# A change to a kernel

A Trainium2 kernel in raw Bass for eight cores. Each change is traced through the code before it is run; then its result is given, and at the end why.

## The inputs

From the reference program:

~~~python
kernel_name = 'mk_sandwich_d1_jaxref_1024_9f6f2f'
~~~

The reference program's inputs, by name, type and shape, before any split over the cores:

~~~text
L0_attn_x: float32 [8, 2048, 1024]
L0_attn_ln1_w: float32 [1024]
L0_attn_ln1_b: float32 [1024]
L0_attn_Wqk: float32 [256, 1024]
L0_attn_bqk: float32 [256]
L0_attn_Wv: float32 [2048, 1024]
L0_attn_bv: float32 [2048]
L0_attn_Wg: float32 [2048, 1024]
L0_attn_bg: float32 [2048]
L0_attn_Wo: float32 [1024, 2048]
L0_attn_bo: float32 [1024]
L0_attn_ln2_w: float32 [1024]
L0_attn_ln2_b: float32 [1024]
L0_attn_gamma: float32 [4, 256]
L0_attn_beta: float32 [4, 256]
L0_attn_pos_emb: float32 [65]
L0_ffn_W_fc: float32 [4096, 1024]
L0_ffn_b_fc: float32 [4096]
L0_ffn_A_fc: float32 [16, 1024]
L0_ffn_B_fc: float32 [4096, 16]
L0_ffn_W_proj: float32 [1024, 4096]
L0_ffn_b_proj: float32 [1024]
L0_ffn_A_proj: float32 [16, 4096]
L0_ffn_B_proj: float32 [1024, 16]
~~~

## The kernel

This version passes the check below. Parts that the changes do not touch are left out, as marked.

~~~python
import math
import numpy as np
import concourse.bass as bass
import concourse.mybir as mybir
# ... lines 5 to 10 stand in the diff
NCORES = 8
T = 2048
D = 1024
DQK = 256
E = 2048
FF = 4096
G = 64
NT = T // 128
ND = D // 128
NF = FF // 128
EPS = 1e-5
PI = math.pi
INV2PI = 1.0 / (2.0 * PI)
# ... lines 24 to 29 stand in the diff
def proj_after(o1):
    return o1 >= 4 and o1 % 3 != 0
NP1 = sum(proj_after(o) for o in range(NF))
class Count:
    def __init__(self):
        self.n = 0
    def up(self):
        self.n += 1
        return 1
def build_nc():
    nc = bass.Bass("TRN2", target_bir_lowering=False)
    dr = lambda name, shape, dt, kind: nc.dram_tensor(name, shape, dt, kind=kind).ap()
    x_h = dr("x", [T, D], F32, "ExternalInput")
    wqk_h = dr("wqk", [128, 8 * DQK], F32, "ExternalInput")
    wv_h = dr("wv", [4, 128, 8 * 512], F32, "ExternalInput")
# ... lines 45 to 47 left out
    wpj_h = dr("wpj", [NF, 128, D], F32, "ExternalInput")
    afc_h = dr("afc", [128, 8 * 32], F32, "ExternalInput")
# ... lines 50 to 69 stand in the diff
    KB = 1024
    RU = 16512
    RW = RU + 64 * KB
    RY = RW + 64 * KB
    RX = RY + 32 * KB
# ... lines 75 to 80 left out
    TAB = at("TAB", 32768, BF16, RU)
    ZX = at("ZX", 32768, BF16, RU)
    ANG = at("ANG", 16384, F32, RU)
    TABv = TAB[:, :].rearrange("p (k s c) -> p k s c", k=4, s=16)
    ANGv = ANG[:, :].rearrange("p (k s c) -> p k s c", k=4, s=8)
    TURN = ANGv[:, :, 2, :]
    RND = ANGv[:, :, 3, :]
# ... lines 88 to 91 left out
    def zx_at(t):
        i = t % 8
        o = ((i // 2) * 16 + 11 + 2 * (i % 2)) * 512
        return ZX[:, o:o + 1024]
    V = at("V", 8192, BF16, RW)
    WA = at("WA", 4096, BF16, RW + 16 * KB)
    WC = at("WC", 4096, BF16, RW + 24 * KB)
    LKT = at("LKT", 4096, BF16, RW + 32 * KB)
    WB = at("WB", 4096, BF16, RW + 40 * KB)
    LQ = at("LQ", 4096, BF16, RW + 48 * KB)
# ... lines 102 to 124 left out
    def y_at(h, c, lo, n):
        o = (h * 8 + c) * 1024 + lo
        return Y[:, o:o + n]
    QK = at("QK", 2 * 1024, BF16, RX)
    UB = at("UB", 2 * 1024, BF16, RX + 4 * KB)
    LKF = at("LKF", 1024, BF16, RX + 8 * KB)
    QQ = at("QQ", 1024, BF16, RX + 10 * KB)
    QKK = at("QKK", 1024, BF16, RX + 12 * KB)
# ... lines 133 to 137 left out
    def stg_at(n):
        return STG[:, (n % 4) * 1024:(n % 4 + 1) * 1024]
    pos = [RC]
    def const(name, cols, dt):
        size = cols * (4 if dt == F32 else 2)
        t = at(name, cols, dt, pos[0])
        pos[0] += (size + 31) // 32 * 32
        return t
    LN2W = const("LN2W", D, BF16)
    LN2B = const("LN2B", D, BF16)
    T1 = const("T1", 1024, BF16)
# ... lines 149 to 164 stand in the diff
    EPSC = const("EPSC", 1, F32)
    E16 = const("E16", 1, F32)
    NE16 = const("NE16", 1, F32)
    PSC = const("PSC", 1, F32)
    ST6 = const("ST6", 4 * 12, F32)
    MV = const("MV", 2 * 8, F32)
    VR = const("VR", 2 * 4, F32)
# ... lines 172 to 177 stand in the diff
    QS2 = const("QS2", 8, F32)
# ... lines 179 to 181 left out
    def bank(b):
        return PP[b // 2][:, (b % 2) * 512:(b % 2 + 1) * 512]
    sm = nc.alloc_semaphore
    ld_s = sm("ld_consts")
# ... lines 186 to 190 left out
    stg_s = [sm("staged%d" % i) for i in range(4)]
    wqk_s = sm("ld_wqk")
    wv_s = [sm("ld_wv%d" % i) for i in range(4)]
    wg_s = [sm("ld_wg%d" % i) for i in range(4)]
# ... lines 195 to 197 left out
    st_s = [sm("x2_stored%d" % i) for i in range(3)]
# ... lines 199 to 204 stand in the diff
    vmm_s = sm("v_mm")
    gmm_s = sm("gate_mm")
    lktmm_s = sm("lkT_mm")
    scmm_s = sm("score_mm")
# ... lines 209 to 214 left out
    t2mm_s = sm("lora2_mm")
# ... lines 216 to 221 stand in the diff
    vev_s = sm("v_out")
    gev_s = sm("gate_out")
# ... lines 224 to 228 left out
    y2ev_s = sm("y2T_out")
# ... lines 230 to 232 left out
    bpj_s = sm("bpj_scaled")
# ... lines 234 to 239 stand in the diff
    rope_s = sm("rope_done")
    lkev_s = sm("lkT_out")
    att_s = sm("att_done")
# ... lines 243 to 250 left out
    with nc.Block() as block:
        @block.sync
        def _(sp):
# ... lines 254 to 287 left out
            for n in range(4, len(order)):
# ... lines 289 to 291 left out
                src = wfc_h[i % NF] if kind == "f" else wpj_h[PORD[i]]
                sp.dma_start(out=stg_at(n), in_=src
# ... lines 294 to 299 stand in the diff
            g.memset(HPI[:, :], PI_LO / 2).then_inc(ms_s, 1)
            g.memset(EPSC[:, :], EPS).then_inc(ms_s, 1)
            for r in range(4):
# ... lines 303 to 314 stand in the diff
            g.dma_start(out=BFCT[:, :], in_=bfct_h).then_inc(lor_s, 16)
            g.wait_ge(vmm_s, 16)
            g.dma_start(out=WA[:, :], in_=wv_h[1]).then_inc(wv_s[1], 16)
            g.wait_ge(gmm_s, 16)
            g.dma_start(out=WB[:, :], in_=wg_h[2]).then_inc(wg_s[2], 16)
            g.wait_ge(att_s, 4)
            g.dma_start(out=WOX[:, 0:4096], in_=wo_h[0]).then_inc(wo_s, 16)
            g.dma_start(out=WOX[:, 4096:8192], in_=wo_h[1]).then_inc(wo_s, 16)
            g.wait_ge(gmm_s, 32)
            g.dma_start(out=WC[:, :], in_=wv_h[2]).then_inc(wv_s[2], 16)
# ... lines 325 to 369 left out
        def _(pe):
# ... lines 371 to 377 stand in the diff
                    for tt in range(4):
# ... lines 379 to 385 stand in the diff
                pe.wait_ge(lkev_s, 2 * r + 1)
                for p in range(4):
                    for c2 in range(2):
                        m = pe.matmul(bank(6)[:, p * 128:(p + 1) * 128],
                                      QKK[:, c2 * 512 + p * 128:
                                          c2 * 512 + (p + 1) * 128],
                                      QQ[:, c2 * 512 + p * 128:
                                         c2 * 512 + (p + 1) * 128],
                                      start=c2 == 0, stop=c2 == 1)
                m.then_inc(scmm_s, 1)
            def v_chunk(gr, k):
# ... lines 397 to 401 left out
                for pr in range(2):
# ... lines 403 to 413 left out
                    for q in range(2):
                        tt = 2 * pr + q
                        for c in range(ND):
                            m = pe.matmul(
                                bank(tt),
                                y_at(k // 2, c, (k % 2) * 512 + tt * 128, 128),
# ... lines 420 to 442 stand in the diff
                    pe.wait_ge(lkev_s, 8)
# ... lines 444 to 451 left out
            def attend(gr, k):
                for e in range(4):
# ... lines 454 to 468 left out
                    for p in range(4):
                        t = 4 * k + p
                        m = pe.matmul(ps[:, p * 128:(p + 1) * 128],
                                      V[:, t * 512 + e * 128:
                                        t * 512 + (e + 1) * 128],
# ... lines 474 to 499 stand in the diff
                for qc in range(2):
                    if k:
                        pe.wait_ge(gev_s, 4 * (k - 1) + 3 + qc)
                    for c in range(ND):
                        m = pe.matmul(bank(4 + qc),
                                      WQK[:, c * 256 + qc * 128:
                                          c * 256 + (qc + 1) * 128],
# ... lines 507 to 525 stand in the diff
                linkv(gr)
# ... lines 527 to 533 left out
            def z2_transpose(u):
                pe.wait_ge(z2ev_s, u + 1)
                if u:
                    pe.wait_ge(y2ev_s, u)
                for c in range(ND):
# ... lines 539 to 545 stand in the diff
                    for c in range(ND):
# ... lines 547 to 612 left out
            for t in range(NT):
# ... lines 614 to 626 left out
                for ei in range(16):
                    lhs = u_at(t // 4, ei)[:, (t % 4) * 128:(t % 4 + 1) * 128]
                    for nh in range(2):
                        m = pe.matmul(ps[:, nh * 512:(nh + 1) * 512], lhs,
# ... lines 631 to 649 stand in the diff
            for i in range(NF):
# ... lines 651 to 685 left out
                ffn2_end(ps, i)
# ... lines 687 to 702 stand in the diff
                if n >= 2:
                    a.wait_ge(rope_s, n - 1)
                if j == 0:
                    a.wait_ge(qkev_s, 2 * r + 2)
                for c2 in range(2):
                    q = (r % 2) * 1024 + c2 * 512
                    o = (n % 2) * 1024 + c2 * 512
                    a.activation(out=UB[:, o:o + 512], in_=QK[:, q:q + 512],
                                 func=ident,
                                 bias=BETT[:, 4 * c2 + hidx:4 * c2 + hidx + 1],
                                 scale=GAMT[:, 4 * c2 + hidx:
                                            4 * c2 + hidx + 1]
                                 ).then_inc(ub_s, 1)
            def v_out(gr, k):
                for tt in range(4):
                    n = 16 * gr + 4 * k + tt
                    a.wait_ge(vmm_s, n + 1)
                    t = 4 * k + tt
                    a.activation(out=V[:, t * 512:(t + 1) * 512],
                                 in_=bank(tt), func=AF.Silu
                                 ).then_inc(vev_s, 1)
            def gate_out(gr, k, e0, e1):
                for e in range(e0, e1):
                    n = 16 * gr + 4 * k + e
                    a.wait_ge(gmm_s, n + 1)
                    ei = 4 * gr + e
# ... lines 729 to 783 stand in the diff
                for m2 in range(2):
# ... lines 785 to 791 left out
                if gr < 2:
                    if gr == 0:
                        a.wait_ge(rope_s, 16)
                    for k in range(4):
                        gate_out(gr + 2, k, 0, 4)
            def ln_step(i):
# ... lines 798 to 807 stand in the diff
                                 bias=LB[:, o:o + 1], scale=LA[:, o:o + 1]
                                 ).then_inc(zev_s, 1)
                if 1 <= i <= NT:
                    u = i - 1
                    a.activation(out=OL[:, :],
                                 in_=ZT[:, (u % 2) * 1024:(u % 2 + 1) * 1024],
                                 func=ident, bias=LB[:, o + 1:o + 2],
                                 scale=LA[:, o + 1:o + 2]).then_inc(olnev_s, 1)
# ... lines 816 to 823 left out
            def y2_out(u):
                a.wait_ge(y2mm_s, u + 1)
                o = (u // 8) * 8192
                y3 = Y[:, o:o + 8192].rearrange("p (c k) -> p c k", c=8)
                a.activation(out=y3[:, :, (u % 8) * 128:(u % 8 + 1) * 128],
                             in_=PP[3][:, :].rearrange("p (c k) -> p c k", c=8),
                             func=ident).then_inc(y2ev_s, 1)
            def h_out(h, o1):
                n = h * NF + o1
                a.wait_ge(fmm_s, n + 1)
                ps = PP[(o1 + 1) % 3 if h == 0 else o1 % 3]
                a.activation(out=H[:, o1 * 1024:(o1 + 1) * 1024],
                             in_=ps[:, :], func=AF.Gelu,
                             bias=BFCC[:, o1:o1 + 1], scale=QS[:, 3:4]
                             ).then_inc(hev_s, 1)
            def lora1_out(h):
                a.wait_ge(t1mm_s, h + 1)
                a.activation(out=T1[:, :], in_=PP[3][:, :], func=ident,
                             scale=QS[:, 5:6]).then_inc(t1ev_s, 1)
            def lora2_out(h):
                a.wait_ge(t2mm_s, h + 1)
                a.activation(out=T2P[:, :], in_=PP[3][:, :], func=ident,
                             bias=E16[:, :], scale=QS2[:, 5:6]
# ... lines 847 to 856 stand in the diff
                             in_=ps[:, :], func=ident, bias=LB[:, o:o + 1],
# ... lines 858 to 879 stand in the diff
            a.activation(out=BPJ[:, :], in_=BPJF[:, :], func=ident,
                         scale=PSC[:, :]).then_inc(bpj_s, 1)
# ... lines 882 to 892 left out
        def _(v):
# ... lines 894 to 896 left out
            def stats(lo, hi, st, mv):
                v.bn_stats(out=ST6[:, st * 12:st * 12 + 6], in_=lo
                           ).then_inc(dv, k_dv.up())
                v.bn_stats(out=ST6[:, st * 12 + 6:st * 12 + 12], in_=hi
                           ).then_inc(dv, k_dv.up())
                v.wait_ge(dv, k_dv.n)
                v.bn_aggr(out=mv, in_=ST6[:, st * 12:st * 12 + 12]
                          ).then_inc(dv, k_dv.up())
            def stage_wait():
                n = staged[0]
# ... lines 907 to 920 stand in the diff
                v.tensor_scalar(out=VR[:, o:o + 4], in0=mv3[:, :, 1],
                                scalar1=1.0 + EPS, scalar2=EPS * EPS,
# ... lines 923 to 943 stand in the diff
                v.wait_ge(freq_s, 1)
                v.tensor_scalar(out=TURN, in0=RND, scalar1=FREQ[:, 0:1],
                                scalar2=INV2PI, op0=OP.mult, op1=OP.mult
                                ).then_inc(dv, k_dv.up())
                v.wait_ge(dv, k_dv.n)
                v.tensor_scalar(out=RND, in0=TURN, scalar1=MAGIC,
                                scalar2=MAGIC, op0=OP.add, op1=OP.subtract
                                ).then_inc(dv, k_dv.up())
                v.wait_ge(dv, k_dv.n)
                v.tensor_tensor(out=TURN, in0=TURN, in1=RND, op=OP.subtract
                                ).then_inc(tabr_s, 1)
                v.wait_ge(tabr_s, 1)
                v.scalar_tensor_tensor(out=RND, in0=TURN, scalar=0.25,
                                       in1=TURN, op0=OP.is_ge,
                                       op1=OP.subtract).then_inc(tabr_s, 1)
            def rope(r, j, d0, d1):
                n = 4 * r + j
                ub = UB[:, (n % 2) * 1024:(n % 2 + 1) * 1024].rearrange(
                    "p (c k) -> p c k", c=2)
                v.wait_ge(ub_s, 2 * n + 2)
                v.wait_ge(rope_s, n)
                v.tensor_mul(out=M1, in0=ub, in1=TABv[:, r, 8:10, :]
                             ).then_inc(dv, k_dv.up())
                v.tensor_mul(out=M2, in0=ub, in1=TABv[:, r, 9:11, :]
                             ).then_inc(dv, k_dv.up())
                v.wait_ge(dv, k_dv.n)
                v.tensor_sub(out=d0, in0=M1[:, 0, :], in1=M1[:, 1, :]
                             ).then_inc(dv, k_dv.up())
                v.tensor_add(out=d1, in0=M2[:, 0, :], in1=M2[:, 1, :]
                             ).then_inc(rope_s, 1)
# ... lines 974 to 1003 stand in the diff
                    ).then_inc(dv, k_dv.up())
# ... lines 1005 to 1008 left out
                ).then_inc(dv, k_dv.up())
# ... lines 1010 to 1059 left out
            def quantise(qsl, dst, done_s):
# ... lines 1061 to 1065 left out
                v.tensor_single_scalar(out=dst, in_=w, scalar=MAGIC,
                                       op=OP.subtract).then_inc(done_s, 1)
# ... lines 1068 to 1071 left out
            def quant_pj(i):
                if i == 12:
                    v.wait_ge(womm_s, NT)
                    v.wait_ge(y2mm_s, NT)
# ... lines 1076 to 1095 stand in the diff
                    "p (t s) -> p t s", s=2)
# ... lines 1097 to 1113 left out
                if i >= 2:
# ... lines 1115 to 1119 left out
                                 ).then_inc(x2_s, 1)
# ... lines 1121 to 1127 stand in the diff
                v.wait_ge(f2mm_s, t + 1)
                stats(ps[:, 0:512], ps[:, 512:1024], 0, mv)
                v.wait_ge(dv, k_dv.n)
                v.scalar_tensor_tensor(
                    out=VR[:, o:o + 1], in0=mv[:, 1:2], scalar=QS2[:, 4:5],
                    in1=EPSC[:, :], op0=OP.mult, op1=OP.add
                ).then_inc(dv, k_dv.up())
# ... lines 1135 to 1141 stand in the diff
                v.wait_ge(dv, k_dv.n)
# ... lines 1143 to 1145 left out
                ).then_inc(lnb_s, 1)
            def final_add(t):
                ou = OUT[:, (t % 2) * 1024:(t % 2 + 1) * 1024]
                v.wait_ge(ofin_s, t + 1)
                v.wait_ge(x2l_s[t % 2], 16 * (t // 2 + 1))
# ... lines 1151 to 1173 stand in the diff
# ... lines 1174 to 1183 left out
            for i in range(17):
                ln_step(i)
                if i == 1:
                    scales(1, QS2)
                    v.scalar_tensor_tensor(
                        out=PSC[:, :], in0=E16[:, :], scalar=QS2[:, 2:3],
                        in1=NE16[:, :], op0=OP.mult, op1=OP.add
                    ).then_inc(qs_s, 1)
# ... lines 1192 to 1202 stand in the diff
                quant_fc(NF + o1)
# ... lines 1204 to 1212 left out
def _prep_inputs(inputs):
    import ml_dtypes
    bf = ml_dtypes.bfloat16
    f32 = np.float32
    ct = lambda a: np.ascontiguousarray(np.asarray(a), dtype=f32)
    col = lambda a, n: ct(np.asarray(a).reshape(n, 128).T)
    def by_group(w):
        wt = np.asarray(w).T.reshape(8, 128, 4, 512)
        return ct(wt.transpose(2, 1, 0, 3).reshape(4, 128, 4096))
# ... lines 1222 to 1227 stand in the diff
    afc = np.zeros((8, 128, 32), f32)
# ... lines 1229 to 1238 left out
    common = {
# ... lines 1240 to 1245 left out
        "afc": ct(afc.transpose(1, 0, 2).reshape(128, 256)),
# ... lines 1247 to 1270 stand in the diff
def kernel(**inputs):
# ... lines 1272 to 1276 left out
~~~

## The check

Each version is built for the chip and then run in the instruction-level simulator with its race detector on. The run must end, and the outputs must be finite and agree with the reference within bounds. A version can fail by a data race, a semaphore race, a deadlock, NaN or inf, wrong values, a read of memory that it has not written, or a refusal by the build. The simulator fills memory that was never written with NaN and refuses most reads of bytes that still belong to an earlier tile.

## Change 1, to the kernel above

~~~diff
--- before.py
+++ after.py
@@ -5,6 +5,7 @@
 from concourse.bass_utils import run_bass_kernel_spmd
 F32 = mybir.dt.float32
 BF16 = mybir.dt.bfloat16
+I32 = mybir.dt.int32
 AX = mybir.AxisListType.X
 AF = mybir.ActivationFunctionType
 OP = mybir.AluOpType
@@ -24,6 +25,7 @@
 PI_LO = float(np.nextafter(np.float32(np.pi), np.float32(0.0)))
 LORA_SCALING = 2.0
 MAGIC = float(1.5 * 2 ** 23)
+RSQRT_BITS = float(0x5f3759df)
 PORD = list(range(16, 20)) + list(range(24, 32)) + list(range(16)) + \
     list(range(20, 24))
 HEAD_ORDER = (3, 0, 2, 1)
@@ -50,20 +52,12 @@
     bfct_h = dr("bfct", [128, 2048], F32, "ExternalInput")
     apj_h = dr("apj", [128, NF * 32], F32, "ExternalInput")
     bpj_h = dr("bpj", [128, D], F32, "ExternalInput")
-    bqk_h = dr("bqk", [128, 2], F32, "ExternalInput")
     bv_h = dr("bv", [2, 1024], F32, "ExternalInput")
-    bg_h = dr("bg", [128, 16], F32, "ExternalInput")
     bo_h = dr("bo", [1, D], F32, "ExternalInput")
-    bfc_h = dr("bfc", [128, NF], F32, "ExternalInput")
-    ln1w_h = dr("ln1w", [128, ND], F32, "ExternalInput")
-    ln1b_h = dr("ln1b", [128, ND], F32, "ExternalInput")
+    cols_h = dr("cols", [128, 146], F32, "ExternalInput")
     ln2w_h = dr("ln2wr", [128, D], F32, "ExternalInput")
     ln2b_h = dr("ln2br", [128, D], F32, "ExternalInput")
-    gam_h = dr("gam", [128, 8], F32, "ExternalInput")
-    bet_h = dr("bet", [128, 8], F32, "ExternalInput")
-    posb_h = dr("posb", [128, G], F32, "ExternalInput")
-    ident_h = dr("identb", [128, 128], BF16, "ExternalInput")
-    ones_h = dr("onesb", [128, 128], BF16, "ExternalInput")
+    ident_h = dr("identb", [128, 256], BF16, "ExternalInput")
     out_h = dr("out", [T, D], F32, "ExternalOutput")
     scr_q = nc.dram_tensor("scr_q", [2, 128], F32, kind="Internal").ap()
     x2_scr = nc.dram_tensor("scr_x2", [T, D], BF16, kind="Internal").ap()
@@ -149,16 +143,18 @@
     BRW = const("BRW", 1024, BF16)
     BFCT = const("BFCT", 2048, BF16)
     AFC = const("AFC", 256, BF16)
-    IDENT = const("IDENT", 128, BF16)
-    ONES = const("ONES", 128, BF16)
-    BIAS64 = const("BIAS64", G, F32)
-    GAMT = const("GAMT", 8, F32)
-    BETT = const("BETT", 8, F32)
-    BQK = const("BQK", 2, F32)
-    BGC = const("BGC", 16, F32)
-    BFCC = const("BFCC", NF, F32)
-    LN1W = const("LN1W", ND, F32)
-    LN1B = const("LN1B", ND, F32)
+    IDON = const("IDON", 256, BF16)
+    IDENT = IDON[:, 0:128]
+    ONES = IDON[:, 128:256]
+    COLS = const("COLS", 146, F32)
+    LN1W = COLS[:, 0:8]
+    LN1B = COLS[:, 8:16]
+    GAMT = COLS[:, 16:24]
+    BETT = COLS[:, 24:32]
+    BQK = COLS[:, 32:34]
+    BGC = COLS[:, 34:50]
+    BFCC = COLS[:, 50:82]
+    BIAS64 = COLS[:, 82:146]
     PIDX = const("PIDX", 1, F32)
     FREQ = const("FREQ", 1, F32)
     HPI = const("HPI", 1, F32)
@@ -172,6 +168,11 @@
     RV = const("RV", 2 * 4, F32)
     LA = const("LA", 2 * 4, F32)
     LB = const("LB", 2 * 4, F32)
+    NM = const("NM", 2 * 4, F32)
+    RY0 = const("RY0", 2 * 4, F32)
+    RT = const("RT", 2 * 4, F32)
+    RYI = RY0.bitcast(I32)
+    VRI = VR.bitcast(I32)
     MXP = const("MXP", 64, F32)
     MXC = const("MXC", 2, F32)
     QS = const("QS", 8, F32)
@@ -199,6 +200,8 @@
     x2l_s = [sm("x2_tile0"), sm("x2_tile1")]
     ot_s = [sm("out_stored0"), sm("out_stored1")]
     idx_s = sm("iotas")
+    pv = sm("pool_step")
+    rs_s = sm("rsqrt_done")
     ms_s = sm("memsets")
     yTmm_s = sm("yT_mm")
     qkmm_s = sm("qk_mm")
@@ -216,6 +219,7 @@
     f2mm_s = sm("ffn2_mm")
     freq_s = sm("freqs")
     lns_s = sm("ln_sqrt")
+    ab_s = sm("ln_bias")
     yev_s = sm("yT_out")
     tab_s = sm("sincos")
     qkev_s = sm("qk_out")
@@ -234,6 +238,7 @@
     ofin_s = sm("ffn_ln_out")
     dv = sm("dve_step")
     tabr_s = sm("angles")
+    guess_s = sm("rsqrt_guess")
     lnv_s = sm("ln_var")
     lnb_s = sm("ln_coefs")
     zdone_s = sm("z_tile")
@@ -294,6 +299,31 @@
                              ).then_inc(stg_s[n % 4], 16)
         @block.gpsimd
         def _(g):
+            k_pv = Count()
+            def rsqrt(k):
+                o = (k % 2) * 4
+                y = RY0[:, o:o + 4]
+                r = RT[:, o:o + 4]
+                g.wait_ge(guess_s, k + 1)
+                for it in range(3):
+                    if it:
+                        g.wait_ge(pv, k_pv.n)
+                    g.tensor_tensor(out=r, in0=y, in1=y, op=OP.mult
+                                    ).then_inc(pv, k_pv.up())
+                    g.wait_ge(pv, k_pv.n)
+                    g.tensor_tensor(out=r, in0=r, in1=VR[:, o:o + 4],
+                                    op=OP.mult).then_inc(pv, k_pv.up())
+                    g.wait_ge(pv, k_pv.n)
+                    g.tensor_scalar(out=r, in0=r, scalar1=-0.5, scalar2=1.5,
+                                    op0=OP.mult, op1=OP.add
+                                    ).then_inc(pv, k_pv.up())
+                    g.wait_ge(pv, k_pv.n)
+                    if it < 2:
+                        g.tensor_tensor(out=y, in0=y, in1=r, op=OP.mult
+                                        ).then_inc(pv, k_pv.up())
+                    else:
+                        g.tensor_tensor(out=RV[:, o:o + 4], in0=y, in1=r,
+                                        op=OP.mult).then_inc(rs_s, 1)
             g.iota(PIDX[:, :], [[1, 1]], channel_multiplier=1,
                    allow_small_or_imprecise_dtypes=True).then_inc(idx_s, 1)
             g.dma_start(out=WQK[:, :], in_=wqk_h).then_inc(wqk_s, 16)
@@ -303,12 +333,18 @@
                 g.dma_start(out=BRW[32 * r:32 * r + 1, :],
                             in_=bv_h[r // 2:r // 2 + 1, :]
                             ).then_inc(brw_s, 16)
-            g.dma_start(out=WA[:, :], in_=wv_h[0]).then_inc(wv_s[0], 16)
             g.iota(RND, [[512, 4], [1, 512]], channel_multiplier=0,
                    allow_small_or_imprecise_dtypes=True).then_inc(idx_s, 1)
             g.memset(ATT[:, :], 0.0).then_inc(ms_s, 1)
+            g.wait_ge(stg_s[2], 16)
+            g.dma_start(out=WA[:, :], in_=wv_h[0]).then_inc(wv_s[0], 16)
+            rsqrt(0)
+            g.wait_ge(stg_s[2], 32)
             g.dma_start(out=WB[:, :], in_=wg_h[0]).then_inc(wg_s[0], 16)
+            rsqrt(1)
+            rsqrt(2)
             g.dma_start(out=WC[:, :], in_=wg_h[1]).then_inc(wg_s[1], 16)
+            rsqrt(3)
             g.dma_start(out=LN2W[:, :], in_=ln2w_h).then_inc(ln2_s, 16)
             g.dma_start(out=LN2B[:, :], in_=ln2b_h).then_inc(ln2_s, 16)
             g.dma_start(out=AFC[:, :], in_=afc_h).then_inc(lor_s, 16)
@@ -371,7 +407,9 @@
             def lk_transpose(r):
                 pe.wait_ge(rope_s, 4 * r + 1)
                 for c2 in range(2):
-                    if c2 == 0:
+                    if r < 3:
+                        pe.wait_ge(yev_s, 8 * r + 15 + c2)
+                    elif c2 == 0:
                         pe.wait_ge(att_s, r)
                     else:
                         pe.wait_ge(lkev_s, 2 * r)
@@ -379,7 +417,7 @@
                         m = pe.matmul(bank(6 + c2)[:, tt * 128:(tt + 1) * 128],
                                       LKF[:, c2 * 512 + tt * 128:
                                           c2 * 512 + (tt + 1) * 128],
-                                      IDENT[:, :], start=True, stop=True)
+                                      IDENT, start=True, stop=True)
                     m.then_inc(lktmm_s, 1)
             def scores(r):
                 pe.wait_ge(rope_s, 4 * r + 3)
@@ -420,23 +458,25 @@
                                 w[:, c * 512:(c + 1) * 512],
                                 start=False, stop=c == ND - 1)
                         m.then_inc(vmm_s, 1)
+            def gate_item(gr, k, e):
+                w = (WB, WC, WB, WA)[gr]
+                if k == 0 and e == 0:
+                    pe.wait_ge(wg_s[gr], 16)
+                ng = 16 * gr + 4 * k + e
+                if gr == 0 and e < 2:
+                    pe.wait_ge(qkev_s, 2 * k + e + 1)
+                else:
+                    pe.wait_ge(gev_s, ng - 1)
+                for c in range(ND):
+                    m = pe.matmul(
+                        bank(4 + ng % 2),
+                        w[:, c * 512 + e * 128:c * 512 + (e + 1) * 128],
+                        y_at(k // 2, c, (k % 2) * 512, 512),
+                        start=c == 0, stop=c == ND - 1)
+                m.then_inc(gmm_s, 1)
             def gate_chunk(gr, k):
-                w = (WB, WC, WB, WA)[gr]
-                if k == 0:
-                    pe.wait_ge(wg_s[gr], 16)
                 for e in range(4):
-                    ng = 16 * gr + 4 * k + e
-                    if gr == 0 and e < 2:
-                        pe.wait_ge(qkev_s, 2 * k + e + 1)
-                    else:
-                        pe.wait_ge(gev_s, ng - 1)
-                    for c in range(ND):
-                        m = pe.matmul(
-                            bank(4 + ng % 2),
-                            w[:, c * 512 + e * 128:c * 512 + (e + 1) * 128],
-                            y_at(k // 2, c, (k % 2) * 512, 512),
-                            start=c == 0, stop=c == ND - 1)
-                    m.then_inc(gmm_s, 1)
+                    gate_item(gr, k, e)
             def linkv(gr):
                 pe.wait_ge(vev_s, 16 * (gr + 1))
                 if gr == 0:
@@ -474,26 +514,24 @@
                                       ATT[:, t * 128:(t + 1) * 128],
                                       start=False, stop=p == 3)
                     m.then_inc(pamm_s, 1)
-            pe.wait_ge(ld_s, 160)
-            pe.wait_ge(ms_s, 3)
-            for k in range(4):
-                pe.wait_ge(zdone_s, 4 * k + 4)
-                done = (0, 1, 2, 2)[k]
-                for c in range(ND):
-                    if c >= 2:
-                        pe.wait_ge(yev_s, 8 * k + c - 1)
-                    elif c == 0 and k:
-                        pe.wait_ge(att_s, done)
-                        pe.wait_ge(yev_s, 8 * k - 1)
-                    elif k:
-                        pe.wait_ge(lkev_s, 2 * done)
-                        pe.wait_ge(yev_s, 8 * k)
-                    for tt in range(4):
-                        m = pe.matmul(
-                            bank(6 + c % 2)[:, tt * 128:(tt + 1) * 128],
-                            zx_at(4 * k + tt)[:, c * 128:(c + 1) * 128],
-                            IDENT[:, :], start=True, stop=True)
-                    m.then_inc(yTmm_s, 1)
+            def y_transpose(k, c):
+                if c >= 2:
+                    pe.wait_ge(yev_s, 8 * k + c - 1)
+                elif c == 0:
+                    pe.wait_ge(zdone_s, 4 * k + 4)
+                    if k >= 2:
+                        pe.wait_ge(att_s, k - 1)
+                elif k >= 2:
+                    pe.wait_ge(lkev_s, 2 * k - 2)
+                if k == 1 and c < 2:
+                    pe.wait_ge(yev_s, 7 + c)
+                for tt in range(4):
+                    m = pe.matmul(
+                        bank(6 + c % 2)[:, tt * 128:(tt + 1) * 128],
+                        zx_at(4 * k + tt)[:, c * 128:(c + 1) * 128],
+                        IDENT, start=True, stop=True)
+                m.then_inc(yTmm_s, 1)
+            def qk_chunk(k):
                 pe.wait_ge(yev_s, 8 * k + 8)
                 if k == 0:
                     pe.wait_ge(wqk_s, 16)
@@ -507,19 +545,28 @@
                                       y_at(k // 2, c, (k % 2) * 512, 512),
                                       start=c == 0, stop=c == ND - 1)
                     m.then_inc(qkmm_s, 1)
-                if k == 0:
+            pe.wait_ge(ld_s, 32)
+            pe.wait_ge(ms_s, 3)
+            for c in range(ND):
+                y_transpose(0, c)
+            for k in range(4):
+                if k:
+                    lk_transpose(k - 1)
+                qk_chunk(k)
+                if k:
+                    scores(k - 1)
+                else:
                     pe.wait_ge(brw_s, 64)
                 v_chunk(0, k)
-                if k < 2:
-                    lk_transpose(k)
-                    scores(k)
-                gate_chunk(0, k)
-            lk_transpose(2)
-            scores(2)
+                for e in range(4):
+                    gate_item(0, k, e)
+                    if k < 3:
+                        for c in (((), (0, 1), (2, 3, 4), (5, 6, 7))[e]):
+                            y_transpose(k + 1, c)
+            lk_transpose(3)
             gate_chunk(1, 0)
+            scores(3)
             gate_chunk(1, 1)
-            lk_transpose(3)
-            scores(3)
             gate_chunk(1, 2)
             gate_chunk(1, 3)
             for gr in range(4):
@@ -539,7 +586,7 @@
                     m = pe.matmul(PP[3][:, c * 128:(c + 1) * 128],
                                   Z2[:, (u % 2) * 1024 + c * 128:
                                      (u % 2) * 1024 + (c + 1) * 128],
-                                  IDENT[:, :], start=True, stop=True)
+                                  IDENT, start=True, stop=True)
                 m.then_inc(y2mm_s, 1)
             def lora1(h):
                 for nh in range(2):
@@ -631,19 +678,19 @@
                                       wo_at(ei)[:, nh * 512:(nh + 1) * 512],
                                       start=False, stop=ei == 15)
                 m.then_inc(womm_s, 1)
-                if t >= 3:
-                    if t == 3:
+                if t >= 5:
+                    if t == 5:
                         pe.wait_ge(gt_s, 64)
-                    z2_transpose(t - 3)
+                    z2_transpose(t - 5)
             pe.wait_ge(lor_s, 32)
-            pe.wait_ge(y2ev_s, 13)
+            pe.wait_ge(y2ev_s, 11)
             lora1(0)
             for o1 in range(NF):
                 ffn1(0, o1)
-                if o1 in (1, 3, 5):
-                    if o1 == 1:
+                if o1 in (0, 1, 3, 5, 7):
+                    if o1 == 0:
                         pe.wait_ge(t1ev_s, 1)
-                    z2_transpose(13 + o1 // 2)
+                    z2_transpose(11 + (o1 + 1) // 2)
             pe.wait_ge(late_s, 32)
             pe.wait_ge(y2ev_s, 16)
             lora2(0)
@@ -687,16 +734,14 @@
         @block.scalar
         def _(a):
             ident = AF.Identity
-            for dst, src in ((IDENT, ident_h), (LN1W, ln1w_h), (LN1B, ln1b_h),
-                             (ONES, ones_h), (BQK, bqk_h), (GAMT, gam_h),
-                             (BETT, bet_h), (BIAS64, posb_h), (BGC, bg_h),
-                             (BFCC, bfc_h)):
-                a.dma_start(out=dst[:, :], in_=src).then_inc(ld_s, 16)
+            k_ab = Count()
+            a.dma_start(out=IDON[:, :], in_=ident_h).then_inc(ld_s, 16)
+            a.dma_start(out=COLS[:, :], in_=cols_h).then_inc(ld_s, 16)
             a.wait_ge(idx_s, 1)
             a.activation(out=FREQ[:, :], in_=PIDX[:, :], func=AF.Exp,
                          scale=-math.log(10000.0) / 128.0
                          ).then_inc(freq_s, 1)
-            a.wait_ge(ld_s, 160)
+            a.wait_ge(ld_s, 32)
             def head(r, j):
                 hidx = HEAD_ORDER[j]
                 n = 4 * r + j
@@ -729,55 +774,54 @@
                     a.activation(out=u_at(k, ei), in_=bank(4 + n % 2),
                                  func=AF.Silu, bias=BGC[:, ei:ei + 1]
                                  ).then_inc(gev_s, 1)
-            for k in range(4):
-                par = k % 2
-                a.wait_ge(lnv_s, k + 1)
-                a.activation(out=LA[:, par * 4:par * 4 + 4],
-                             in_=RV[:, par * 4:par * 4 + 4], func=AF.Sqrt
-                             ).then_inc(lns_s, 1)
-                for c in range(ND):
-                    a.wait_ge(yTmm_s, 8 * k + c + 1)
-                    a.activation(out=y_at(k // 2, c, (k % 2) * 512, 512),
-                                 in_=bank(6 + c % 2), func=ident,
-                                 bias=LN1B[:, c:c + 1],
-                                 scale=LN1W[:, c:c + 1]).then_inc(yev_s, 1)
-                if k == 0:
-                    a.wait_ge(tabr_s, 1)
-                    a.wait_ge(ms_s, 2)
-                    a.activation(out=TABv[:, :, 9, :], in_=TURN, func=AF.Sin,
-                                 scale=2 * PI_LO).then_inc(tab_s, 1)
-                    a.wait_ge(tabr_s, 2)
-                    for s in (8, 10):
-                        a.activation(out=TABv[:, :, s, :], in_=RND,
-                                     func=AF.Sin, bias=HPI[:, :],
-                                     scale=-2 * PI_LO).then_inc(tab_s, 1)
+            def y_out(k, c):
+                a.wait_ge(yTmm_s, 8 * k + c + 1)
+                a.activation(out=y_at(k // 2, c, (k % 2) * 512, 512),
+                             in_=bank(6 + c % 2), func=ident,
+                             bias=LN1B[:, c:c + 1], scale=LN1W[:, c:c + 1]
+                             ).then_inc(yev_s, 1)
+            def qk_out(k):
                 for qc in range(2):
                     a.wait_ge(qkmm_s, 2 * k + qc + 1)
-                    a.activation(out=QK[:, par * 1024 + qc * 512:
-                                        par * 1024 + (qc + 1) * 512],
-                                 in_=bank(4 + qc), func=AF.Silu,
-                                 bias=BQK[:, qc:qc + 1]).then_inc(qkev_s, 1)
-                if k < 2:
-                    head(k, 0)
-                    head(k, 1)
-                    v_out(0, k)
+                    q = (k % 2) * 1024 + qc * 512
+                    a.activation(out=QK[:, q:q + 512], in_=bank(4 + qc),
+                                 func=AF.Silu, bias=BQK[:, qc:qc + 1]
+                                 ).then_inc(qkev_s, 1)
+            for c in range(ND):
+                y_out(0, c)
+            a.wait_ge(tabr_s, 1)
+            a.wait_ge(ms_s, 2)
+            a.activation(out=TABv[:, :, 9, :], in_=TURN, func=AF.Sin,
+                         scale=2 * PI_LO).then_inc(tab_s, 1)
+            a.wait_ge(tabr_s, 2)
+            for sl in (8, 10):
+                a.activation(out=TABv[:, :, sl, :], in_=RND, func=AF.Sin,
+                             bias=HPI[:, :], scale=-2 * PI_LO
+                             ).then_inc(tab_s, 1)
+            for k in range(4):
+                qk_out(k)
+                head(k, 0)
+                head(k, 1)
+                v_out(0, k)
+                if k < 3:
+                    gate_out(0, k, 0, 2)
+                    y_out(k + 1, 0)
                     head(k, 2)
+                    y_out(k + 1, 1)
+                    gate_out(0, k, 2, 3)
+                    for c in (2, 3, 4):
+                        y_out(k + 1, c)
+                    gate_out(0, k, 3, 4)
+                    for c in (5, 6, 7):
+                        y_out(k + 1, c)
                     head(k, 3)
+                else:
                     gate_out(0, k, 0, 4)
-                elif k == 2:
-                    v_out(0, k)
-                    gate_out(0, k, 0, 4)
-                else:
-                    head(2, 0)
-                    head(2, 1)
-                    v_out(0, k)
-                    head(2, 2)
-                    gate_out(0, k, 0, 2)
-                    head(2, 3)
-                    gate_out(0, k, 2, 4)
-            for j in range(4):
-                head(3, j)
-                gate_out(1, j // 2, 2 * (j % 2), 2 * (j % 2) + 2)
+                    head(k, 2)
+                    gate_out(1, 0, 0, 2)
+                    head(k, 3)
+                    gate_out(1, 0, 2, 4)
+            gate_out(1, 1, 0, 4)
             gate_out(1, 2, 0, 4)
             gate_out(1, 3, 0, 4)
             for gr in range(4):
@@ -798,10 +842,16 @@
                 o = (i % 2) * 4
                 lo = 0 if i < NT else i - NT + 1
                 hi = min(i + 1, 3)
-                a.wait_ge(lnv_s, 4 + i + 1)
+                a.wait_ge(lnv_s, i + 1)
                 a.activation(out=LA[:, o + lo:o + hi], in_=RV[:, o + lo:o + hi],
                              func=AF.Sqrt).then_inc(lns_s, 1)
-                a.wait_ge(lnb_s, 4 + i + 1)
+                a.wait_ge(lns_s, i + 1)
+                for j in range(lo, hi):
+                    a.activation(out=LB[:, o + j:o + j + 1],
+                                 in_=NM[:, o + j:o + j + 1], func=ident,
+                                 scale=LA[:, o + j:o + j + 1]
+                                 ).then_inc(ab_s, k_ab.up())
+                a.wait_ge(ab_s, k_ab.n)
                 if i < NT:
                     a.activation(out=ZT[:, (i % 2) * 1024:(i % 2 + 1) * 1024],
                                  in_=PP[i % 3][:, :], func=ident,
@@ -847,10 +897,10 @@
                              ).then_inc(t2ev_s, 1)
             def final_out(t, ps):
                 o = (t % 2) * 4
-                a.wait_ge(lnv_s, 22 + t + 1)
+                a.wait_ge(lnv_s, 18 + t + 1)
                 a.activation(out=LA[:, o + 3:o + 4], in_=RV[:, o:o + 1],
                              func=AF.Sqrt).then_inc(lns_s, 1)
-                a.wait_ge(lnb_s, 22 + t + 1)
+                a.wait_ge(lnb_s, t + 1)
                 if t >= 2:
                     a.wait_ge(ot_s[t % 2], 16 * (t // 2))
                 a.activation(out=OUT[:, (t % 2) * 1024:(t % 2 + 1) * 1024],
@@ -858,22 +908,26 @@
                              scale=LA[:, o:o + 1]).then_inc(ofin_s, 1)
             for i in range(NT):
                 ln_step(i)
-                if i >= 3:
-                    y2_out(i - 3)
+                if i >= 5:
+                    y2_out(i - 5)
             a.wait_ge(qs_s, 1)
             lora1_out(0)
             ln_step(16)
             h_out(0, 0)
+            y2_out(11)
             h_out(0, 1)
-            y2_out(13)
+            y2_out(12)
             ln_step(17)
             h_out(0, 2)
             h_out(0, 3)
-            y2_out(14)
+            y2_out(13)
             h_out(0, 4)
             h_out(0, 5)
+            y2_out(14)
+            h_out(0, 6)
+            h_out(0, 7)
             y2_out(15)
-            for o1 in range(6, NF):
+            for o1 in range(8, NF):
                 h_out(0, o1)
             a.wait_ge(qs_s, 3)
             a.wait_ge(late_s, 32)
@@ -907,14 +961,12 @@
                 staged[0] += 1
                 v.wait_ge(stg_s[n % 4], 16 * (n // 4 + 1))
                 return stg_at(n)
-            def ln_in(k):
+            def x_stats(k):
                 par = k % 2
                 mv3 = MV[:, par * 8:par * 8 + 8].rearrange(
                     "p (t s) -> p t s", s=2)
-                tiles = []
                 for tt in range(4):
                     x = stage_wait()
-                    tiles.append(x)
                     stats(x[:, 0:512], x[:, 512:1024], tt, mv3[:, tt, :])
                 o = par * 4
                 v.wait_ge(dv, k_dv.n)
@@ -923,21 +975,21 @@
                                 op0=OP.mult, op1=OP.add
                                 ).then_inc(dv, k_dv.up())
                 v.wait_ge(dv, k_dv.n)
-                v.reciprocal(out=RV[:, o:o + 4], in_=VR[:, o:o + 4]
-                             ).then_inc(lnv_s, 1)
-                v.wait_ge(lns_s, k + 1)
-                v.scalar_tensor_tensor(
-                    out=LB[:, o:o + 4], in0=mv3[:, :, 0], scalar=-1.0,
-                    in1=LA[:, o:o + 4], op0=OP.mult, op1=OP.mult
-                ).then_inc(lnb_s, 1)
-                v.wait_ge(lnb_s, k + 1)
+                v.tensor_scalar(out=RYI[:, o:o + 4], in0=VRI[:, o:o + 4],
+                                scalar1=-0.5, scalar2=RSQRT_BITS, op0=OP.mult,
+                                op1=OP.add).then_inc(guess_s, 1)
+            def x_norm(k):
+                par = k % 2
+                o = par * 4
+                v.wait_ge(rs_s, k + 1)
+                if k >= 2:
+                    v.wait_ge(yTmm_s, 8 * (k - 1))
                 for tt in range(4):
-                    if k >= 2 and tt == 0:
-                        v.wait_ge(yTmm_s, 8 * (k - 1))
-                    v.tensor_scalar(out=zx_at(4 * k + tt), in0=tiles[tt],
-                                    scalar1=LA[:, o + tt:o + tt + 1],
-                                    scalar2=LB[:, o + tt:o + tt + 1],
-                                    op0=OP.mult, op1=OP.add
+                    m = MV[:, par * 8 + 2 * tt:par * 8 + 2 * tt + 1]
+                    v.tensor_scalar(out=zx_at(4 * k + tt),
+                                    in0=stg_at(4 * k + tt), scalar1=m,
+                                    scalar2=RV[:, o + tt:o + tt + 1],
+                                    op0=OP.subtract, op1=OP.mult
                                     ).then_inc(zdone_s, 1)
             def tables():
                 v.wait_ge(idx_s, 2)
@@ -974,30 +1026,36 @@
             LKT3 = LKT[:, :].rearrange("p (t k) -> p t k", t=NT)
             pc3 = bank(6).rearrange("p (c k) -> p c k", c=4)
             sq3 = SQ[:, :].rearrange("p (c k) -> p c k", c=4)
-            def rotate(r):
-                if r == 0:
+            def rotate(r, j):
+                if r == 0 and j == 0:
                     v.wait_ge(tab_s, 3)
+                if j == 0:
+                    if r:
+                        v.wait_ge(lktmm_s, 2 * r)
+                    rope(r, 0, LKF[:, 0:512], LKF[:, 512:1024])
+                elif j == 1:
+                    if r:
+                        v.wait_ge(scmm_s, r)
+                    rope(r, 1, QQ[:, 0:512], QQ[:, 512:1024])
+                elif j == 2:
+                    rope(r, 2, QKK[:, 0:512], QKK[:, 512:1024])
                 else:
-                    v.wait_ge(lktmm_s, 2 * r)
-                rope(r, 0, LKF[:, 0:512], LKF[:, 512:1024])
-                if r:
-                    v.wait_ge(scmm_s, r)
-                rope(r, 1, QQ[:, 0:512], QQ[:, 512:1024])
-                rope(r, 2, QKK[:, 0:512], QKK[:, 512:1024])
-                rope(r, 3, LQ[:, r * 512:(r + 1) * 512],
-                     LQ[:, T + r * 512:T + (r + 1) * 512])
+                    rope(r, 3, LQ[:, r * 512:(r + 1) * 512],
+                         LQ[:, T + r * 512:T + (r + 1) * 512])
+            def lk_out(r):
                 for c2 in range(2):
                     v.wait_ge(lktmm_s, 2 * r + c2 + 1)
                     v.tensor_copy(
                         out=LKT3[:, 4 * r:4 * r + 4, c2 * 128:(c2 + 1) * 128],
                         in_=bank(6 + c2).rearrange("p (t k) -> p t k", t=4)
                     ).then_inc(lkev_s, 1)
+            def attention(r):
                 v.wait_ge(scmm_s, r + 1)
                 at3 = ATT[:, r * 512:(r + 1) * 512].rearrange(
                     "p (c k) -> p c k", c=4)
                 for hf in range(2):
                     q = slice(64 * hf, 64 * hf + 64)
-                    b3 = BIAS64[q, :].unsqueeze(1).broadcast_to([64, 4, 64])
+                    b3 = COLS[q, 82:146].unsqueeze(1).broadcast_to([64, 4, 64])
                     v.scalar_tensor_tensor(
                         out=sq3[q, :, :], in0=pc3[q, :, 64 * hf:64 * hf + 64],
                         scalar=1.0 / G, in1=b3, op0=OP.mult, op1=OP.add
@@ -1076,20 +1134,18 @@
                     for b in range(3):
                         v.wait_ge(st_s[b], 16 * len(range(b, NT, 3)))
                 quantise(QS2, wpj_at(PORD[i]), q2_s)
-            def ln_small(i, n, o, lo, hi, mv3):
+            def ln_small(o, lo, hi, mv3):
                 v.wait_ge(dv, k_dv.n)
                 v.tensor_scalar(out=VR[:, o + lo:o + hi],
                                 in0=mv3[:, lo:hi, 1], scalar1=1.0, scalar2=EPS,
                                 op0=OP.mult, op1=OP.add
                                 ).then_inc(dv, k_dv.up())
+                v.tensor_single_scalar(out=NM[:, o + lo:o + hi],
+                                       in_=mv3[:, lo:hi, 0], scalar=-1.0,
+                                       op=OP.mult).then_inc(dv, k_dv.up())
                 v.wait_ge(dv, k_dv.n)
                 v.reciprocal(out=RV[:, o + lo:o + hi], in_=VR[:, o + lo:o + hi]
                              ).then_inc(lnv_s, 1)
-                v.wait_ge(lns_s, n)
-                v.scalar_tensor_tensor(
-                    out=LB[:, o + lo:o + hi], in0=mv3[:, lo:hi, 0],
-                    scalar=-1.0, in1=LA[:, o + lo:o + hi], op0=OP.mult,
-                    op1=OP.mult).then_inc(lnb_s, 1)
             def ln_step(i):
                 par = i % 2
                 mv3 = MV[:, par * 8:par * 8 + 8].rearrange(
@@ -1121,7 +1177,7 @@
                     v.wait_ge(x2_s, u + 1)
                     stats(xb[:, 0:512], xb[:, 512:1024], 2, mv3[:, 2, :])
                 lo = 0 if i < NT else i - NT + 1
-                ln_small(i, 4 + i + 1, par * 4, lo, min(i + 1, 3), mv3)
+                ln_small(par * 4, lo, min(i + 1, 3), mv3)
             def final(t, ps):
                 o = (t % 2) * 4
                 mv = MV[:, (t % 2) * 8:(t % 2) * 8 + 2]
@@ -1135,7 +1191,7 @@
                 v.wait_ge(dv, k_dv.n)
                 v.reciprocal(out=RV[:, o:o + 1], in_=VR[:, o:o + 1]
                              ).then_inc(lnv_s, 1)
-                v.wait_ge(lns_s, 22 + t + 1)
+                v.wait_ge(lns_s, 18 + t + 1)
                 v.tensor_tensor(out=LA[:, o:o + 1], in0=LA[:, o + 3:o + 4],
                                 in1=QS2[:, 3:4], op=OP.mult
                                 ).then_inc(dv, k_dv.up())
@@ -1151,23 +1207,31 @@
                 v.tensor_add(out=ou, in0=ou,
                              in1=X2T[:, (t % 2) * 1024:(t % 2 + 1) * 1024]
                              ).then_inc(out_s, 1)
+            x_stats(0)
+            x_norm(0)
+            v.wait_ge(ld_s, 32)
+            v.wait_ge(ms_s, 3)
+            tables()
+            v.tensor_single_scalar(out=E16[:, :], in_=PIDX[:, :], scalar=16.0,
+                                   op=OP.is_equal).then_inc(dv, k_dv.up())
+            v.wait_ge(dv, k_dv.n)
+            v.tensor_scalar(out=NE16[:, :], in0=E16[:, :], scalar1=-1.0,
+                            scalar2=1.0, op0=OP.mult, op1=OP.add
+                            ).then_inc(dv, k_dv.up())
             for k in range(4):
-                ln_in(k)
-                if k == 0:
-                    tables()
-                    v.tensor_single_scalar(out=E16[:, :], in_=PIDX[:, :],
-                                           scalar=16.0, op=OP.is_equal
-                                           ).then_inc(dv, k_dv.up())
-                    v.wait_ge(dv, k_dv.n)
-                    v.tensor_scalar(out=NE16[:, :], in0=E16[:, :],
-                                    scalar1=-1.0, scalar2=1.0, op0=OP.mult,
-                                    op1=OP.add).then_inc(dv, k_dv.up())
-                    v.wait_ge(ld_s, 160)
-                    v.wait_ge(ms_s, 3)
-                if k < 2:
-                    rotate(k)
-            rotate(2)
-            rotate(3)
+                if k:
+                    lk_out(k - 1)
+                if k < 3:
+                    x_stats(k + 1)
+                if k:
+                    attention(k - 1)
+                rotate(k, 0)
+                if k < 3:
+                    x_norm(k + 1)
+                for j in range(1, 4):
+                    rotate(k, j)
+            lk_out(3)
+            attention(3)
             maxes(6)
             for gr in range(3):
                 for k in range(4):
@@ -1192,11 +1256,11 @@
             n_pj = 0
             for o1 in range(4, NF):
                 quant_fc(o1)
+                if o1 == 4:
+                    ln_step(17)
                 if proj_after(o1):
                     quant_pj(n_pj)
                     n_pj += 1
-                if o1 == 5:
-                    ln_step(17)
             for i in range(n_pj, NF):
                 quant_pj(i)
             for o1 in range(4):
@@ -1222,6 +1286,10 @@
     idx = np.arange(G)
     dist = np.clip(np.abs(idx[:, None] - idx[None, :]), 0, 32)
     posb = np.asarray(inputs["L0_attn_pos_emb"])[dist]
+    gam = np.asarray(inputs["L0_attn_gamma"]).reshape(4, 2, 128)
+    gam = gam.transpose(2, 1, 0).reshape(128, 8)
+    bet = np.asarray(inputs["L0_attn_beta"]).reshape(4, 2, 128)
+    bet = bet.transpose(2, 1, 0).reshape(128, 8)
     wqk = np.asarray(inputs["L0_attn_Wqk"]).T.reshape(8, 128, 256)
     wo = np.asarray(inputs["L0_attn_Wo"]).T.reshape(4, 4, 128, D)
     wfc = np.asarray(inputs["L0_ffn_W_fc"]).reshape(NF, 128, 8, 128)
@@ -1247,24 +1315,19 @@
         "bfct": bfct,
         "apj": ct(apj.transpose(1, 0, 2).reshape(128, NF * 32)),
         "bpj": bpj,
-        "bqk": col(inputs["L0_attn_bqk"], 2),
         "bv": ct(np.asarray(inputs["L0_attn_bv"]).reshape(2, 1024)),
-        "bg": col(inputs["L0_attn_bg"], 16),
         "bo": ct(np.asarray(inputs["L0_attn_bo"]).reshape(1, D)),
-        "bfc": col(inputs["L0_ffn_b_fc"], NF),
-        "ln1w": col(inputs["L0_attn_ln1_w"], ND),
-        "ln1b": col(inputs["L0_attn_ln1_b"], ND),
+        "cols": ct(np.concatenate([
+            col(inputs["L0_attn_ln1_w"], ND), col(inputs["L0_attn_ln1_b"], ND),
+            gam, bet, col(inputs["L0_attn_bqk"], 2),
+            col(inputs["L0_attn_bg"], 16), col(inputs["L0_ffn_b_fc"], NF),
+            np.concatenate([posb, posb], axis=0)], axis=1)),
         "ln2wr": ct(np.broadcast_to(np.asarray(inputs["L0_attn_ln2_w"]),
                                     (128, D))),
         "ln2br": ct(np.broadcast_to(np.asarray(inputs["L0_attn_ln2_b"]),
                                     (128, D))),
-        "gam": ct(np.asarray(inputs["L0_attn_gamma"]).reshape(4, 2, 128)
-                  .transpose(2, 1, 0).reshape(128, 8)),
-        "bet": ct(np.asarray(inputs["L0_attn_beta"]).reshape(4, 2, 128)
-                  .transpose(2, 1, 0).reshape(128, 8)),
-        "posb": ct(np.concatenate([posb, posb], axis=0)),
-        "identb": np.eye(128, dtype=bf),
-        "onesb": np.ones((128, 128), dtype=bf),
+        "identb": np.concatenate([np.eye(128, dtype=bf),
+                                  np.ones((128, 128), dtype=bf)], axis=1),
     }
     x = np.ascontiguousarray(np.asarray(inputs["L0_attn_x"]), dtype=f32)
     return [dict(common, x=x[i]) for i in range(NCORES)]
~~~

### Trace

**Step 1. Inventory, in diff order.**
- I32 and RSQRT_BITS are added.
- The small column inputs are packed into `cols` [128,146] and COLS. Identity and ones are packed into IDON [128,256].
- New SBUF constants NM, RY0 and RT, with int32 views RYI and VRI.
- New semaphores pv, rs_s, ab_s, guess_s.
- Pool gains `rsqrt(k)`, and its WA/WB/WC DMAs are respaced by waits on `stg_s[2]`.
- PE: `lk_transpose` takes new waits. `gate_item`, `y_transpose` and `qk_chunk` are split out and interleaved on banks 4 to 7.
- PE: `z2_transpose` moves from `t - 3` to `t - 5`, and its tail moves to o1 in (0,1,3,5,7).
- ACT: `ld_s` waits become 32; `y_out` and `qk_out` are interleaved; `ln_step` now writes LB itself from NM; `y2_out` moves from `i - 3` to `i - 5`; the final counts change.
- DVE: `ln_in` becomes `x_stats` and `x_norm`; `rotate`, `lk_out` and `attention` are separated; `ln_small` drops its wait on lns_s; `ln_step(17)` moves.
- The host packs the inputs.

**Step 2. Packed constants.** Two DMAs give `ld_s` = 32, which is what PE, ACT and DVE wait for. The slices have widths 8, 8, 8, 8, 2, 16, 32 and 64, total 146. The host concatenation uses the same order: ln1w, ln1b, gam, bet, bqk, bg, bfc, posb. `COLS[q, 82:146]` is BIAS64. The layout agrees.

**Step 3. Does the guess compute a usable start?** `x_stats` writes VR, waits on dv, then forms `-0.5*bits + 0x5f3759df` over int32 views. The Trainium skill's VectorE page says integers are converted to fp32, exact only below 2^24. The loss is some tens of units in the bit pattern, small beside the guess error. Three Newton rounds `r = 1.5 - 0.5*y*y*VR` follow, and the last writes RV = y*r. `x_norm` computes (x - mean)*RV, which equals the former x*LA - mean*LA.

**Step 4. Pool ordering inside rsqrt.** Each dependent operation follows `g.wait_ge(pv, k_pv.n)`. The first read of RY0 follows `guess_s >= k+1`. DVE rewrites VR, RY0 and MV of one parity only after `x_norm(k)` passed `rs_s >= k+1`. RV of parity k%2 is rewritten by Pool after guess k+3, which DVE issues after `x_norm(k)`. All operands are in SBUF, so Pool may use them.

**Step 5. Can the Pool waits block the x stream?** `stg_s[2] >= 16` is met by tile 2. Then `rsqrt(0)` runs, and `x_norm(0)` is what lets tile 6 be consumed later. `stg_s[2] >= 32` needs tile 6 loaded, hence only group 0 released. The exact slot-free wait on SP is left out, but `x_norm(0)` depends on nothing later in Pool. There is no cycle here.

**Step 6. Banks 6 and 7.**
- `y_transpose(1,0)` waits yev 7, and c=1 waits 8: `y_out(0,6)` and `y_out(0,7)`. For c>=2, yev 8k+c-1 is `y_out(k,c-2)`, the same bank.
- `lk_transpose(0)` waits yev 15 and 16, the reads of `y(1,6)` and `y(1,7)`. For r=2 the values are 31 and 32.
- `y_transpose(2,0)` waits att 1, and c=1 waits lkev 2. For k=3 they are 2 and 4.
- `lk_transpose(3)` waits att 3 and lkev 6.

Each reuse of these banks has its reader's count.

**Step 7. Does the new interleave cycle?** PE, k=0: g0, g1, y(1,0), y(1,1), g2, y2 to y4, g3, y5 to y7. ACT follows the same order, with head(0,2) between y(1,0) and y(1,1). head(0,2) needs `rope_s >= 1`, from `rotate(0,0)`, which DVE runs before `x_norm(1)`. In the last trip, head(3,3) follows `gate_out(1,0,0,2)`, and PE issues `gate_chunk(1,0)` before `scores(3)`. This part drains.

**Step 8. LayerNorm counts.** `ln_step(i)` waits lnv i+1, and 18 steps precede the finals, which use 18+t+1. lnb_s is incremented only by the finals, so t+1 fits. ACT waits lns_s before reading LA, and ab_s before using LB. NM is complete before the reciprocal raises lnv_s, through the dv wait.

**Step 9. The delayed y2 pipeline: is Z2's depth enough?** Z2 has two buffers: `Z2[:, (u % 2) * 1024 + ...`. `ln_step` column 2 first appears at i=2 (`hi = min(i + 1, 3)`) and lasts until i=17, so tile u is normalised in step u+2. ACT lines 816-823 are left out. They end `ln_step`, and z2ev_s has to be raised for u there or thereabouts.

Old order: after `ln_step(i-1)`, ACT ran `y2_out(i-4)`, which waits `y2mm_s >= i-3`. That is exactly the transpose of tile i-4, whose buffer step i overwrites with tile i-2.

New order: PE at t=5 runs `z2_transpose(0)`. At t=6 it runs `z2_transpose(1)`, which first does `pe.wait_ge(y2ev_s, 1)`. That increment comes from `y2_out(0)`, which ACT runs only after `ln_step(5)`. `ln_step(5)` writes tile 3 into Z2 buffer 1, which still holds tile 1. A guard on that write needs `y2mm_s >= 2`, meaning `z2_transpose(1)` complete.

So ACT in `ln_step(5)` waits for PE's tile 1; PE's tile 1 waits for `y2_out(0)`; and `y2_out(0)` stands behind `ln_step(5)` on ACT's FIFO queue. That is a cycle with no timing freedom.

**Step 10. Could another placement break the cycle?** PE stays stuck inside t=6 whichever o1 values the tail uses. `ln_step(4)` is fine: tile 2 replaces tile 0, and `z2_transpose(0)` has no y2ev wait. If lines 816-823 held no guard, the old code would still be ordered by `y2_out(i-4)`. The new code would then overwrite tile 1 before PE is even allowed to read it, which is wrong data; and nothing would hold `ln_step(4)`'s write of tile 2 behind `z2_transpose(0)`'s read of tile 0, a data race. Both readings fail; which applies depends on the unseen wait.

**Step 11. The tail.** `ln_step(16)` writes tile 14 over tile 12, while `y2_out(11)` now follows it. `z2_transpose(12)` needs y2ev 12, so the same cycle would recur.

**Step 12. Weighing.** The projection phase closes on its counts. The y2 lag of five steps does not fit two Z2 buffers. With the usual guard on the buffer, PE and ACT stop at t=6 and `ln_step(5)` on every schedule; without it, a race on Z2 is met instead. The forecast is a deadlock, with the race as the alternative.

Verdict before the run: it deadlocks (chance of passing: 6 in 100).

### Result

The version deadlocked.

~~~text
DeadlockException: Deadlock detected!
simulate(): machine quiescent with 5 timeline(s) still parked — deadlock:
  Core 0: ACT waits for PE, PE waits for ACT.
  Core 0: ACT is stuck at I-6733 (EventSemaphore, just before kernel.py:870): y2T_mm (Sem145) is 1 and must be >= 2. PE I-3138 (Matmult, kernel.py:586) would add 1, but comes 8 instructions after I-3130, where PE is stuck; 14 more instructions would add to it.
  Core 0: PE is stuck at I-3130 (EventSemaphore, just before kernel.py:586): y2T_out (Sem163) is 0 and must be >= 1. ACT I-6736 (Activation, kernel.py:878) would add 1, but comes 3 instructions after I-6733, where ACT is stuck; 15 more instructions would add to it.
  Core 0: PL is stuck at I-623 (EventSemaphore, just before kernel.py:383): z2_out (Sem162) is 3 and must be >= 4. ACT I-6734 (Activation, kernel.py:870) would add 1, but comes 1 instruction after I-6733, where ACT is stuck; 12 more instructions would add to it.
  Core 0: DVE is stuck at I-7936 (EventSemaphore, just before kernel.py:952): z2_out (Sem162) is 3 and must be >= 4. ACT I-6734 (Activation, kernel.py:870) would add 1, but comes 1 instruction after I-6733, where ACT is stuck; 12 more instructions would add to it.
  Core 0: SP is stuck at I-290 (EventSemaphore, just before kernel.py:298): wfc_quant (Sem183) is 4 and must be >= 5. DVE I-8215 (TensorScalarPtr, kernel.py:1124) would add 1, but comes 279 instructions after I-7936, where DVE is stuck; 59 more instructions would add to it.
~~~

## Trying a fix

Steps 9 and 11 found it: ACT, in `ln_step(5)`, needs y2T_mm 2; PE, in `z2_transpose(1)`, needs y2T_out 1 from the later `y2_out(0)`. A repair must finish `y2_out(i - 5)` before `ln_step(i)`: lag four in both loops, with the tail realigned.

~~~diff
--- before.py
+++ after.py
@@ -679,17 +679,17 @@
                                       start=False, stop=ei == 15)
                 m.then_inc(womm_s, 1)
-                if t >= 5:
-                    if t == 5:
+                if t >= 4:
+                    if t == 4:
                         pe.wait_ge(gt_s, 64)
-                    z2_transpose(t - 5)
+                    z2_transpose(t - 4)
             pe.wait_ge(lor_s, 32)
-            pe.wait_ge(y2ev_s, 11)
+            pe.wait_ge(y2ev_s, 12)
             lora1(0)
             for o1 in range(NF):
                 ffn1(0, o1)
-                if o1 in (0, 1, 3, 5, 7):
+                if o1 in (0, 1, 3, 5):
                     if o1 == 0:
                         pe.wait_ge(t1ev_s, 1)
-                    z2_transpose(11 + (o1 + 1) // 2)
+                    z2_transpose(12 + (o1 + 1) // 2)
             pe.wait_ge(late_s, 32)
             pe.wait_ge(y2ev_s, 16)
@@ -909,24 +909,21 @@
             for i in range(NT):
                 ln_step(i)
-                if i >= 5:
-                    y2_out(i - 5)
+                if i >= 4:
+                    y2_out(i - 4)
             a.wait_ge(qs_s, 1)
             lora1_out(0)
             ln_step(16)
             h_out(0, 0)
-            y2_out(11)
+            y2_out(12)
             h_out(0, 1)
-            y2_out(12)
+            y2_out(13)
             ln_step(17)
             h_out(0, 2)
             h_out(0, 3)
-            y2_out(13)
+            y2_out(14)
             h_out(0, 4)
             h_out(0, 5)
-            y2_out(14)
-            h_out(0, 6)
-            h_out(0, 7)
             y2_out(15)
-            for o1 in range(8, NF):
+            for o1 in range(6, NF):
                 h_out(0, o1)
             a.wait_ge(qs_s, 3)
~~~

`ln_step(5)` now follows `y2_out(0)`, so `z2_transpose(1)` can finish at t=5. The loops cover tiles 0 to 11. Tile 12 follows `ffn1(0, 0)`, before which `lora1_out(0)` and `y2_out(11)` can complete; tile 13 follows `ffn1(0, 1)` and frees `ln_step(17)`. Both sides still total 16. The risk is a hidden wait in `ffn1` or a later fault that the deadlock hid; four quantised blocks, as the message shows, make the first unlikely. Chance of passing: 83 in 100.

The patched version passed the check.

The pass confirms that lag four in both loops, with the realigned tail, clears the cycle; it was not run on a chip. The patch cures the fault, giving up one of the five steps of lag and the tail's transpose at `o1 == 7`. No hunk was tested alone. "A repair must finish `y2_out(i - 5)` before `ln_step(i)`" is too strong: by the printed counts a third Z2 buffer would also let lag five run, if SBUF has room for it; that was not tried.

## Why change 1 failed

The rule is in the code: Z2 has two halves, selected by `(u % 2) * 1024`, and `z2_transpose(u)` waits for `y2_out(u - 1)`, so the lag of `y2_out` must let a half's transpose finish before `ln_step` refills that half. The kernel before the change used `z2_transpose(t - 3)` and `y2_out(i - 3)`, which met it.

A chip would be harmed too. The Trainium skill's TensorE and PSUM pages call ScalarE's queue strict FIFO, and its hang page lists unsatisfiable semaphore waits as a cause.

The trace in hindsight. Step 9 decided it. It supposed a guard that stands in left-out lines, and step 10 kept a race on Z2 as the alternative; the wait in the message settles that the guard exists. Step 11's recurrence, `z2_transpose(12)` needing the twelfth y2 output while `ln_step(16)` needs thirteen transposes, holds by count but was never reached; the patched version puts `y2_out(11)` after `ln_step(15)` and so lacks it.

To carry over. When a consumer's lag in a software pipeline is lengthened, compare it with the buffer depth: write out, for one middle trip, which tile the producer overwrites and whether the step that frees it is queued behind that same producer, or waits on another queue for a step that is.
